# A change to a kernel

A Trainium2 kernel in raw Bass. Each change is traced through the code before it is run; then its result is given, and at the end why.

## The inputs

From the reference program:

~~~python
kernel_name = 'mk_gnn_resnorm_d1_gnn_r64_0eac73'
_drawn_inputs = setup_inputs
def setup_inputs(seed: int=0):
    np.random.seed(seed)
    _w = jnp.asarray
    def _rec_inputs():
        import jax
        import jax.numpy as jnp
        _gk = jax.random.key(seed)
        x = -0.000202 + 1 * jax.random.normal(jax.random.fold_in(_gk, 1), (100000, 128), jnp.float32)
        src = jax.random.randint(jax.random.fold_in(_gk, 2), (50000,), 0, 100000, jnp.int32)
        dst = jnp.minimum((100000 * jax.random.uniform(jax.random.fold_in(_gk, 3), (50000,)) ** 2.0).astype(jnp.int32), 99999)
        _o = jnp.argsort(dst, stable=True)
        src = src[_o]
        dst = dst[_o]
        return (x, src, dst)
    x, src, dst = _rec_inputs()
    def _L0_gnn_setup():
        import jax, jax.numpy as jnp
        import numpy as np
        N_NODES = 50000
        N_EDGES = 12500
        IN_CH = 128
        OUT_CH = 128
        key = jax.random.key(seed)
        k1, k2, k3, k4 = jax.random.split(key, 4)
        x = jax.random.normal(k1, (N_NODES, IN_CH), dtype=jnp.float32)
        edge_index = jax.random.randint(k2, (2, N_EDGES), 0, N_NODES, dtype=jnp.int64)
        W = jax.random.normal(k3, (OUT_CH, IN_CH), dtype=jnp.float32) / np.sqrt(IN_CH)
        b = jax.random.normal(k4, (OUT_CH,), dtype=jnp.float32) * 0.01
        agg_weight = jnp.ones((1,), dtype=jnp.float32)
        return {'x': x, 'edge_index': edge_index, 'W': W, 'b': b, 'agg_weight': agg_weight}
    _L0_gnn_all = _L0_gnn_setup()
    _L0_gnn_in = {k: v for k, v in _L0_gnn_all.items() if k in ('W', 'b', 'agg_weight')}
    del _L0_gnn_all
    return {'x': x, 'src': src, 'dst': dst, 'L0_gnn_W': _L0_gnn_in['W'], 'L0_gnn_b': _L0_gnn_in['b'], 'L0_gnn_agg_weight': _L0_gnn_in['agg_weight']}
def setup_inputs(seed=0):
    import zlib
    import numpy as np
    out = dict(_drawn_inputs(seed))
    spreads = {}
    factors = {'L0_gnn_b': 8.0}
    for name, (base, spread) in spreads.items():
        noise = np.random.default_rng([zlib.crc32(name.encode()), seed]).standard_normal(out[name].shape)
        drawn = base * np.exp(spread * noise) if base else spread * noise
        out[name] = jnp.asarray(drawn.astype(out[name].dtype))
    for name, factor in factors.items():
        out[name] = (out[name] * factor).astype(out[name].dtype)
    return out
~~~

## The kernel

This version passes the check below. Parts that the changes do not touch are left out, as marked.

~~~python
import concourse.bass as bass
from concourse import mybir
from contextlib import ExitStack
def gnn_resnorm_kernel(nc, x, src, dst, W, b, agg_weight, hi_scratch, out, most=128):
    f32, i32 = mybir.dt.float32, mybir.dt.int32
    bf16, f16 = mybir.dt.bfloat16, mybir.dt.float16
    ALU, ACT, AX = mybir.AluOpType, mybir.ActivationFunctionType, mybir.AxisListType.X
    P = 128
    N, D = x.shape
    E = src.shape[0]
    GN = 4 * P
    G = N // GN
    PL = (N - G * GN) // 4
    GA = G + 1
    NP = GA // 2
    NB = 5 * NP
    TAIL = 64
    FIRST = [-(-2 * GN * k // 5) for k in range(6)]
    WIN = [(FIRST[k] - TAIL) % GN for k in range(5)]
    WIDTH = [FIRST[k + 1] - FIRST[k] + TAIL for k in range(5)]
    SW = max(WIDTH) + max(WIDTH) % 2
    TAIL_FROM = 2 * GN - 5 * TAIL
    LO = 16
    LO_BITS = 4
    HI = 64
    NS = HI * LO // 2
    C = -(-E // P)
    BC = 16
    B = -(-C // BC)
    CA = B * BC
    KB = 4
    PAD = 1 << 17
    FULL = 1 << 30
    RING = 8
    R = 4
    RX = 8
    EPS = 1e-5
    assert NS >= NB and 1 << LO_BITS == LO and CA <= KB * P and GA % R == 0 and GN == 512 and NB <= 512 and N <= 1 << 17
    ctx = ExitStack()
    with ctx:
        def sb(name, shape, dt=f32):
            return ctx.enter_context(nc.sbuf_tensor(name, shape, dt))
        def sem(name):
            return ctx.enter_context(nc.semaphore(name))
        def at_least(eng, s, count):
            if not isinstance(count, int) or count > 0:
                eng.wait_ge(s, count)
        ones = sb("ones", [P, P])
        ident = sb("ident", [P, P])
# ... lines 50 to 52 left out
        not_earlier = sb("not_earlier", [P, 4, P], bf16)
        iota_nb = sb("iota_nb", [P, NB], f16)
        iota_win = sb("iota_win", [P, 2 * GN])
        iota_hi = sb("iota_hi", [P, HI, BC], bf16)
        part = sb("part", [P, 1])
        ones_deg = sb("ones_deg", [P, P], bf16)
        eps = sb("eps", [P, 1])
        w_sb = sb("w_sb", [P, P])
        wT = sb("wT", [P, P])
        b_bc = sb("b_bc", [P, D])
        aw = sb("aw", [P, 1])
# ... lines 64 to 66 left out
        b3 = sb("b3", [P, D], bf16)
        src_rows = sb("src_rows", [P, KB, P], i32)
        dst_rows = sb("dst_rows", [P, KB, P], i32)
# ... lines 70 to 73 left out
        chunk = sb("chunk", [P, KB, P], i32)
        bucket = sb("bucket", [P, KB, P], i32)
        word1 = sb("word1", [P, KB, P], i32)
        word2 = sb("word2", [P, KB, P], i32)
        hi_rows = sb("hi_rows", [P, KB, P], bf16)
        turn = sb("turn", [P, 5, KB, P])
        t_col = sb("t_col", [P, KB * P])
        hi_col = sb("hi_col", [P, KB * P], bf16)
        lo_col = sb("lo_col", [P, KB * P], bf16)
        w1_col = sb("w1_col", [P, KB * P])
        ratio_col = sb("ratio_col", [P, KB * P])
        w2_col = sb("w2_col", [P, KB * P])
        src_col = sb("src_col", [P, KB * P])
        dst_col = sb("dst_col", [P, KB * P])
# ... lines 88 to 106 left out
        turned = turn[:].rearrange("p a k r -> p (a k r)")
        tab1, tab2 = turned[:, 0:NB], turned[:, NB:2 * NB]
        emp, low4 = (turned[:, i * NB:(i + 1) * NB].bitcast(i32) for i in (2, 3))
        tabi = sb("tabi", [P, NB], i32)
        tabq = sb("tabq", [P, NB], i32)
        table = sb("table", [P, NB, 2], i32)
        now = sb("now", [P, RX // 2, 5, 2], i32)
        xg = sb("xg", [P, RX // 2, 5, D])
        with ExitStack() as sorting:
            def sort_sb(name, shape, dt):
                return sorting.enter_context(nc.sbuf_tensor(name, shape, dt))
            oh_lo = sort_sb("oh_lo", [P, B, LO, BC], bf16)
            oh_hi = sort_sb("oh_hi", [P, B, HI, BC], bf16)
            hi_row = sort_sb("hi_row", [P, 2, BC * P], bf16)
            oh_hiT = sort_sb("oh_hiT", [P, 2, BC * P], bf16)
            same_hi = sort_sb("same_hi", [P, 2, 4, P], bf16)
# ... lines 123 to 131 left out
        aggT = sb("aggT", [P, 2, GN])
        deg = sb("deg", [P, 2, GN], bf16)
# ... lines 134 to 152 left out
        bank = [ctx.enter_context(nc.psum_tensor(f"bank{i}", [P, 512], f32)) for i in range(8)]
        TABLES = bank[0:2]
        PREFIX = bank[2:4]
        SORT = bank[4:6]
        SAME = bank[6:8]
        AGG, OUT, DEG = bank[0:2], bank[2:4], bank[4:6]
        pT, pM, pR, pC = (bank[i][:, 0:P] for i in range(4))
        s_fill = sem("s_fill")
        s_const = sem("s_const")
        s_made = sem("s_made")
        s_edges = sem("s_edges")
        s_w = sem("s_w")
        s_bp = sem("s_bp")
        s_rows = sem("s_rows")
        s_cols = sem("s_cols")
        s_cvt = sem("s_cvt")
        s_scratch = sem("s_scratch")
        s_ohk = sem("s_ohk")
        s_hist = sem("s_hist")
        s_excess = sem("s_excess")
# ... lines 173 to 187 left out
        s_own = sem("s_own")
# ... lines 189 to 206 left out
        s_h = sem("s_h")
# ... lines 208 to 232 left out
        def lagging(first, second):
            for k in range(B):
                first(k, k % 2, lambda lo, hi, k=k: second(k - 1, 1 - k % 2, lo, hi) if k else None)
            second(B - 1, (B - 1) % 2, 0, C - (B - 1) * BC)
        def rounds(eng, stages):
            def step(stage, many, v):
                g = many * (SPAN * R) + v
                pair = many * (SPAN * R // 2) + v // 2
                turns = many * SPAN + v // R
                pair_turns = many * (SPAN * R // RX) + v // RX
                stage(g, v % R, turns, pair, v % RX // 2, pair_turns)
            def static(i):
                for stage, lag in stages:
                    if 0 <= i - lag < GA:
                        step(stage, 0, i - lag)
            for i in range(SPAN * R):
                static(i)
            with eng.Fori(1, (GA // R - 1) // SPAN) as many:
                for u in range(SPAN * R):
                    for stage, lag in stages:
                        step(stage, many, u - lag)
            for i in range(GA - R, GA + max(lag for _, lag in stages)):
                static(i)
        SPAN = 4
# ... lines 257 to 259 left out
        def _(sp):
            sp.wait_ge(s_fill, 2)
            full = E // (P * P)
            r = (E - full * P * P) // P
            done = (full * P + r) * P
            for rows, arr in ((src_rows, src), (dst_rows, dst)):
                sp.dma_start(rows[:, 0:full, :], arr[0:full * P * P].rearrange("(k r p) -> r k p", r=P, p=P)
                             ).then_inc(s_edges, 16)
                sp.dma_start(rows[0:r, full, :], arr[full * P * P:done].rearrange("(r p) -> r p", p=P)
                             ).then_inc(s_edges, 16)
                sp.dma_start(rows[r:r + 1, full, 0:E - done], arr[done:E].rearrange("(r p) -> r p", r=1)
                             ).then_inc(s_edges, 16)
            sp.dma_start(w_sb[:], W).then_inc(s_w, 16)
            sp.dma_start(b_bc[:], b.rearrange("(o d) -> o d", o=1).broadcast_to([P, D])).then_inc(s_w, 16)
            sp.dma_start(aw[:], agg_weight.rearrange("(o d) -> o d", o=1).broadcast_to([P, 1])).then_inc(s_w, 16)
            sp.wait_ge(s_rows, 1)
            sp.dma_start(hi_scratch.rearrange("(k r p) -> r k p", r=P, p=P), hi_rows[:]).then_inc(s_scratch, 16)
            sp.wait_ge(s_scratch, 16)
            def load_rows(k):
                at_least(sp, s_hiT, k - 1)
                sp.dma_start(hi_row[:, k % 2], hi_scratch[k * (BC * P):(k + 1) * (BC * P)].rearrange(
                    "(o n) -> o n", o=1).broadcast_to([P, BC * P])).then_inc(s_hrow[k % 2], 16)
            load_rows(0)
            load_rows(1)
            sp.wait_ge(s_excess, 1)
            sp.dma_start(excess_row[:].rearrange("o (h c) -> o h c", h=HI), excess[:]).then_inc(s_excess_row, 16)
            sp.wait_ge(s_spill, 2)
            sp.dma_start(spilled[:], spill_row[:, 0:NS].rearrange("o (h c) -> o h c", h=HI)).then_inc(s_spilled, 16)
            for k in range(2, B):
                load_rows(k)
# ... lines 290 to 296 left out
                def pass_group(g, rows, p):
                    sp.wait_ge(z_store, g * 16 + 16)
                    sp.dma_start(h[0:p, 0], rows).then_inc(z_h, 16)
                    sp.wait_ge(z_norm, g + 1)
                    sp.dma_start(rows, h[0:p, 0]).then_inc(z_store, 16)
# ... lines 302 to 307 left out
                def load(g, u, n, pair, m, mn):
                    at_least(sp, s_h, g - R + 1)
                    if isinstance(g, int) and g == G:
                        sp.dma_start(xt[0:PL, u], x[G * GN:N, :].rearrange("(p j) d -> p j d", j=4)).then_inc(s_x[u], 16)
                    else:
                        sp.dma_start(xt[:, u], x[bass.ds(g * GN, GN), :].rearrange("(p j) d -> p j d", j=4)
                                     ).then_inc(s_x[u], 16)
                def store(g, u, n, pair, m, mn):
                    sp.wait_ge(s_y, 4 * g + 4)
                    if isinstance(g, int) and g == G:
                        sp.dma_start(out[G * GN:N, :].rearrange("(p j) d -> p j d", j=4), y[0:PL, u]).then_inc(s_st[u], 16)
                    else:
                        sp.dma_start(out[bass.ds(g * GN, GN), :].rearrange("(p j) d -> p j d", j=4), y[:, u]
                                     ).then_inc(s_st[u], 16)
# ... lines 322 to 325 left out
        def _(pool):
            nc.gpsimd.memset(src_rows[:], PAD).then_inc(s_fill, 1)
            nc.gpsimd.memset(dst_rows[:], PAD).then_inc(s_fill, 1)
            nc.gpsimd.memset(ones[:], 1.0).then_inc(s_made, 1)
            nc.gpsimd.iota(iota_hi[:], [[1, HI], [0, BC]], base=0, channel_multiplier=0,
                           allow_small_or_imprecise_dtypes=True).then_inc(s_const, 1)
            nc.gpsimd.iota(part[:], [[0, 1]], base=0, channel_multiplier=1,
                           allow_small_or_imprecise_dtypes=True).then_inc(s_const, 1)
            pool.wait_ge(s_made, 1)
            nc.gpsimd.affine_select(out=ident[:], in_=ones[:], compare_op=ALU.is_equal, fill=0.0, base=0,
                                    pattern=[[-1, P]], channel_multiplier=1).then_inc(s_const, 1)
            nc.gpsimd.affine_select(out=earlier[:], in_=ones[:], compare_op=ALU.is_gt, fill=0.0, base=0,
                                    pattern=[[-1, P]], channel_multiplier=1).then_inc(s_const, 1)
            nc.gpsimd.affine_select(out=later[:], in_=ones[:], compare_op=ALU.is_gt, fill=0.0, base=0,
                                    pattern=[[1, P]], channel_multiplier=-1).then_inc(s_const, 1)
            nc.gpsimd.iota(iota_nb[:], [[1, NB]], base=0, channel_multiplier=0,
                           allow_small_or_imprecise_dtypes=True).then_inc(s_const, 1)
            nc.gpsimd.iota(iota_win[:].rearrange("p (a n) -> p a n", a=2), [[0, 2], [1, GN]], base=0, channel_multiplier=0,
                           allow_small_or_imprecise_dtypes=True).then_inc(s_const, 1)
            nc.gpsimd.memset(eps[:], EPS).then_inc(s_const, 1)
            nc.gpsimd.memset(ones_deg[:], 1.0).then_inc(s_const, 1)
            nc.gpsimd.memset(zero_row[:], 0.0).then_inc(s_const, 1)
            nc.gpsimd.memset(origin[:], 0.0).then_inc(s_const, 1)
            nc.gpsimd.memset(before_now[:], 0.0).then_inc(s_const, 1)
            nc.gpsimd.memset(b3[:], 0.0).then_inc(s_const, 1)
            pool.wait_ge(s_const, 13)
            pool.wait_ge(s_cvt, 8)
            nc.gpsimd.tensor_copy(src_idx[:], src_col[:]).then_inc(z_init, 1)
            nc.gpsimd.tensor_copy(dst_idx[:], dst_col[:]).then_inc(z_init, 1)
            nc.gpsimd.memset(xg[:], 0.0).then_inc(s_clean, 1)
            pool.wait_ge(s_over, 1)
            flag = pool.value_load(over[0:1, 0:1], min_val=0, max_val=1)
            last_node = pool.to_reg(N - 1)
            with pool.If(flag):
                pool.wait_ge(s_place, C)
                nc.gpsimd.memset(xg1[:], 0.0).then_inc(z_init, 1)
                nc.gpsimd.memset(hg[:], 0.0).then_inc(z_init, 1)
                pool.wait_ge(z_seed, 16)
                pool.wait_ge(z_init, 4)
                with pool.Fori(0, C) as c:
                    pool.wait_ge(z_now, 2 * c + 2)
                    pool.nop(nofuse=True)
                    nc.gpsimd.indirect_dma_start(
                        out=xg1[:], out_offset=None, in_=x, in_offset=bass.IndirectOffsetOnAxis(ap=now_dst[:], axis=0),
                        bounds_check=last_node, oob_is_err=False).then_inc(z_xg, 16)
                    nc.gpsimd.indirect_dma_start(
                        out=hg[:], out_offset=None, in_=out, in_offset=bass.IndirectOffsetOnAxis(ap=now_src[:], axis=0),
                        bounds_check=last_node, oob_is_err=False).then_inc(z_hg, 16)
                    pool.wait_ge(z_hnew, c + 1)
                    pool.nop(nofuse=True)
                    nc.gpsimd.indirect_dma_start(
                        out=out, out_offset=bass.IndirectOffsetOnAxis(ap=widx[:], axis=0), in_=msg[:], in_offset=None,
                        bounds_check=last_node, oob_is_err=False).then_inc(z_scat, 16)
                    pool.wait_ge(z_scat, c * 16 + 16)
                    pool.nop(nofuse=True)
            with pool.Else():
                pool.wait_ge(s_clean, 1)
                def gather(g, u, n, pair, m, mn):
                    if u % 2 == 0:
                        pool.wait_ge(s_idx, pair + 1)
                        pool.nop(nofuse=True)
                    for k, landed in ((0, s_g0), (1, s_g12), (2, s_g12)) if u % 2 == 0 else ((3, s_g34), (4, s_g34)):
                        nc.gpsimd.indirect_dma_start(
                            out=xg[:, m, k], out_offset=None, in_=x,
                            in_offset=bass.IndirectOffsetOnAxis(ap=now[:, m, k, 0:1], axis=0),
                            bounds_check=last_node, oob_is_err=False).then_inc(landed[m], 16)
                rounds(pool, [(gather, 0)])
        @block.tensor
        def _(pe):
            pe.wait_ge(s_const, 4)
            pe.wait_ge(s_w, 48)
            nc.tensor.transpose(bank[7][:, 0:P], w_sb[:], ident[:]).then_inc(s_cols, 1)
            pe.wait_ge(s_rows, 7)
            for j, rows in enumerate((turn[:, 0], turn[:, 1], turn[:, 2], word1[:].bitcast(f32), turn[:, 3],
                                      turn[:, 4], word2[:].bitcast(f32))):
                for k in range(KB):
                    last = nc.tensor.transpose(bank[j][:, k * P:(k + 1) * P], rows[:, k, :], ident[:])
                last.then_inc(s_cols, 1)
            pe.wait_ge(s_cvt, 8)
            for k in range(B):
                pe.wait_ge(s_ohk, k + 1)
                for i in range(BC):
                    last = nc.tensor.matmul(SORT[0][0:HI, 0:LO], oh_hi[:, k, :, i], oh_lo[:, k, :, i],
                                            start=(k == 0 and i == 0), stop=(k == B - 1 and i == BC - 1),
                                            skip_group_check=True)
            last.then_inc(s_hist, 1)
            pe.wait_ge(s_mx, 1)
            nc.tensor.transpose(SORT[1][0:1, 0:HI], most_hi[:], ident[0:HI, 0:HI]).then_inc(s_mxT, 1)
            pe.wait_ge(s_zero, 1)
            def count(k, q, place_some):
                hot = lambda i: oh_hiT[:, q, i * P:(i + 1) * P]
                def prefix():
                    at_least(pe, s_bnow, k - 1)
                    for i in range(BC):
                        left = BC - i
                        nc.tensor.matmul(PREFIX[q][0:HI, (i + 1) * LO:(BC + 1) * LO].rearrange("h (c l) -> h c l", l=LO),
                                         oh_hi[:, k, :, i], oh_lo[:, k, :, i].unsqueeze(1).broadcast_to([P, left, LO]),
                                         start=(i == 0), stop=False, skip_group_check=True)
                    if k:
                        pe.wait_ge(s_bnow, k)
                        carried = before_now[:, 1 - q, BC * LO:(BC + 1) * LO]
                    else:
                        pe.wait_ge(s_origin, 2)
                        carried = origin[:]
                    nc.tensor.matmul(PREFIX[q][0:HI, 0:(BC + 1) * LO].rearrange("h (c l) -> h c l", l=LO),
                                     ident_bf[:, 0:HI], carried.unsqueeze(1).broadcast_to([P, BC + 1, LO]),
                                     start=False, stop=True, skip_group_check=True).then_inc(s_prefix, 1)
                def same(c):
                    at_least(pe, s_samec, k * 4 + (c - 1))
                    nc.tensor.matmul(SAME[c % 2][:], ident_bf[:], not_earlier[:].rearrange("p c e -> p (c e)"),
                                     start=True, stop=False, skip_group_check=True)
                    for j in range(4):
                        last = nc.tensor.matmul(SAME[c % 2][:, j * P:(j + 1) * P], hot(4 * c + j), hot(4 * c + j),
                                                start=False, stop=True, skip_group_check=True)
                    last.then_inc(s_same, 1)
                def add(c):
                    pe.wait_ge(s_samec, k * 4 + (c + 1))
                    for j in range(4):
                        i = 4 * c + j
                        ranks = SORT[q][:, i * LO:(i + 1) * LO]
                        nc.tensor.matmul(ranks, hot(i), before_now[:, q, i * LO:(i + 1) * LO], start=True, stop=False,
                                         skip_group_check=True)
                        last = nc.tensor.matmul(ranks, same_hi[:, c % 2, j], oh_lo[:, k, :, i], start=False, stop=True,
                                                skip_group_check=True)
                    return last
                prefix()
                pe.wait_ge(s_hiT, k + 1)
                same(0)
                same(1)
                place_some(0, 4)
                pe.wait_ge(s_bnow, k + 1)
                at_least(pe, s_own, k - 1)
                add(0)
                same(2)
                add(1)
                same(3)
                place_some(4, 8)
                add(2)
                add(3).then_inc(s_q, 1)
                place_some(8, BC)
            def place(k, q, lo, hi):
                for i in range(lo, hi):
                    pe.wait_ge(s_oh, k * (2 * BC) + (2 * i + 2))
                    pe.wait_ge(s_oh2, k * BC + (i + 1))
                    for w, hot in ((0, oh_s1[:, i % RING]), (1, oh_s2[:, i % RING])):
                        last = nc.tensor.matmul(TABLES[w][:, 0:NB], hot, oh_t[:, i % RING], start=(k == 0 and i == 0),
                                                stop=False, skip_group_check=True)
                    last.then_inc(s_place, 1)
# ... lines 474 to 487 left out
            with pe.Else():
                pe.wait_ge(s_dec, 2)
                def aggregate(g, u, n, pair, m, mn):
# ... lines 491 to 508 left out
                    for of_deg in (False, True):
                        for i, (ring, half, k, lo, hi) in enumerate(parts):
# ... lines 511 to 514 left out
                            else:
                                nc.tensor.matmul(AGG[q][:, at:at + hi - lo], xg[:, ring, k], sel[:, half, k, lo:hi],
                                                 start=(i == 0), stop=(i == len(parts) - 1), skip_group_check=True)
                    last.then_inc(s_agg, 1)
                def project(g, u, n, pair, m, mn):
                    pe.wait_ge(s_aggc, 2 * g + 2)
                    at_least(pe, s_h, g - 1)
                    q = u % 2
                    for j in range(4):
                        nodes = slice(j * P, (j + 1) * P)
                        nc.tensor.matmul(OUT[q][:, nodes], aggT[:, q, nodes], wT[:], start=(j == 0), stop=False,
                                         skip_group_check=True)
                        last = nc.tensor.matmul(OUT[q][:, nodes], deg[:, q, nodes], b3[:], start=False, stop=True,
                                                skip_group_check=True)
                    last.then_inc(s_out, 1)
                rounds(pe, [(aggregate, 0), (project, 1)])
        @block.vector
        def _(dve):
            step_no = [0]
            def after(ins):
                step_no[0] += 1
                ins.then_inc(s_bp, 1)
                dve.wait_ge(s_bp, step_no[0])
            V = nc.vector
            LSR, LSL, AND, OR, XOR = (ALU.logical_shift_right, ALU.logical_shift_left, ALU.bitwise_and,
                                      ALU.bitwise_or, ALU.bitwise_xor)
            dve.wait_ge(s_edges, 96)
            V.tensor_scalar(e0[:], src_rows[:], 3, 7, AND, LSL)
            after(V.tensor_scalar(e1[:], src_rows[:], 2, P - 1, LSR, AND))
            V.tensor_scalar(e2[:], src_rows[:], GN, None, AND)
# ... lines 545 to 553 left out
            V.tensor_scalar(e0[:], bucket[:], LO_BITS, None, LSR)
            after(V.tensor_scalar(e1[:], bucket[:], LO - 1, None, AND))
            V.tensor_copy(hi_rows[:], e0[:]).then_inc(s_rows, 1)
            V.tensor_copy(turn[:, 0], chunk[:]).then_inc(s_rows, 1)
            V.tensor_copy(turn[:, 1], e0[:]).then_inc(s_rows, 1)
            V.tensor_copy(turn[:, 2], e1[:]).then_inc(s_rows, 1)
            dve.wait_ge(s_rows, 4)
            V.tensor_scalar(e2[:], dst_rows[:], 4, 16, LSR, LSL)
            after(V.tensor_scalar(e0[:], pos[:], 16, None, LSL))
            V.tensor_scalar(word1[:], e2[:], FULL, None, OR)
            V.tensor_scalar(e1[:], dst_rows[:], 15, 25, AND, LSL)
            after(V.tensor_scalar(e0[:], e0[:], FULL, None, OR))
            V.tensor_tensor(word2[:], e0[:], e1[:], OR).then_inc(s_rows, 1)
            V.tensor_copy(turn[:, 3], src_rows[:]).then_inc(s_rows, 1)
            V.tensor_copy(turn[:, 4], dst_rows[:]).then_inc(s_rows, 1)
            dve.wait_ge(s_cols, 8)
            V.tensor_copy(w1_col[:], bank[3][:]).then_inc(s_cvt, 1)
            V.tensor_copy(hi_col[:], bank[1][:]).then_inc(s_cvt, 1)
            V.tensor_copy(lo_col[:], bank[2][:]).then_inc(s_cvt, 1)
            dve.wait_ge(s_cvt, 8)
            dve.wait_ge(s_const, 13)
            for k in range(B):
                cols = slice(k * BC, (k + 1) * BC)
                V.tensor_tensor(oh_lo[:, k], lo_col[:, cols].unsqueeze(1).broadcast_to([P, LO, BC]),
                                iota_hi[:, 0:LO], ALU.is_equal)
                V.tensor_tensor(oh_hi[:, k], hi_col[:, cols].unsqueeze(1).broadcast_to([P, HI, BC]),
                                iota_hi[:], ALU.is_equal).then_inc(s_ohk, 1)
            V.tensor_copy(ident_bf[:], ident[:])
            V.tensor_scalar(not_earlier[:], later[:].unsqueeze(1).broadcast_to([P, 4, P]), -1.0, None, ALU.add
                            ).then_inc(s_zero, 1)
            V.memset(spill_row[:, 0:1], 0.0).then_inc(s_spill, 1)
            after(V.reciprocal(ratio_col[:], w1_col[:]))
            V.tensor_tensor(ratio_col[:], w2_col[:], ratio_col[:], ALU.mult).then_inc(s_zero, 1)
            dve.wait_ge(s_hist, 1)
            after(V.tensor_copy(counts[:], SORT[0][0:HI, 0:LO]))
            heads, tails = (counts[:].rearrange("h (c two) -> h c two", two=2)[:, :, i] for i in range(2))
            V.scalar_tensor_tensor(excess[:], heads, -float(P), tails, ALU.add, ALU.add).then_inc(s_excess, 1)
            dve.wait_ge(s_excess_row, 16)
            V.tensor_tensor_scan(spill_row[:, 1:NS + 1], excess_row[:], zero_row[:], 0.0, ALU.add, ALU.max
# ... lines 593 to 595 left out
            V.tensor_copy(origins[:, :, 0], spilled[:]).then_inc(s_origin, 1)
            V.tensor_tensor(origins[:, :, 1], spilled[:], heads, ALU.add).then_inc(s_origin, 1)
            after(V.tensor_tensor(head_end[:], spilled[:], heads, ALU.add))
            V.tensor_reduce(most_hi[:], head_end[:], AX, ALU.max).then_inc(s_mx, 1)
            def rank(k, q, hots_some):
                dve.wait_ge(s_hrow[q], 16 * (k // 2) + 16)
                at_least(dve, s_q, k - 1)
                V.tensor_scalar(oh_hiT[:, q], hi_row[:, q], part[:], None, ALU.is_equal).then_inc(s_hiT, 1)
                hots_some(0, BC)
                dve.wait_ge(s_q, k + 1)
                V.tensor_tensor(own[:], SORT[q][:, 0:BC * LO].rearrange("p (c l) -> p c l", l=LO),
                                oh_lo[:, k].rearrange("p l c -> p c l"), ALU.mult).then_inc(s_own, 1)
                dve.wait_ge(s_own, k + 1)
                V.tensor_reduce(place_at[:], own[:], AX, ALU.add).then_inc(s_place_at, 1)
                dve.wait_ge(s_place_at, k + 1)
                V.tensor_scalar(beyond[:], place_at[:], float(P), None, ALU.is_ge).then_inc(s_beyond, 1)
                dve.wait_ge(s_beyond, k + 1)
                V.scalar_tensor_tensor(slot[:, q], beyond[:], -float(P), place_at[:], ALU.mult, ALU.add).then_inc(s_slot, 1)
                V.tensor_tensor(t_now[:, q], beyond[:], t_col[:, k * BC:(k + 1) * BC], ALU.add).then_inc(s_slot, 1)
            def spread(k, q, lo, hi):
                dve.wait_ge(s_slot, 2 * k + 2)
                for i in range(lo, hi):
                    at_least(dve, s_place, k * BC + (i - RING + 1))
                    V.tensor_scalar(oh_s1[:, i % RING], iota_nb[:, 0:P], slot[:, q, i:i + 1],
                                    w1_col[:, k * BC + i:k * BC + i + 1], ALU.is_equal, ALU.mult).then_inc(s_oh, 1)
                    V.tensor_scalar(oh_t[:, i % RING], iota_nb[:], t_now[:, q, i:i + 1], None, ALU.is_equal).then_inc(s_oh, 1)
            dve.wait_ge(s_mxT, 1)
            after(V.tensor_reduce(most_all[:], SORT[1][0:1, 0:HI], AX, ALU.max))
            V.tensor_scalar(over[:], most_all[:], float(most), None, ALU.is_gt).then_inc(s_over, 1)
            lagging(rank, spread)
            after(V.tensor_copy(b_parts[:, 0], b_bc[0:3]))
# ... lines 627 to 638 left out
            V.tensor_scalar(emp, i1, FULL, FULL, XOR, AND)
            V.tensor_scalar(low4, i2, 15 << 25, 25, AND, LSR)
            after(V.tensor_scalar(tabi[:], i1, 8191 << 16, 12, AND, LSR))
            after(V.tensor_tensor(low4, low4, emp, OR))
            after(V.tensor_tensor(table[:, :, 0], tabi[:], low4, OR))
            after(V.tensor_scalar(emp, emp, 20, None, LSR))
            after(V.tensor_scalar(tabq[:], i2, (GN - 1) << 16, 16, AND, LSR))
            after(V.tensor_tensor(table[:, :, 1], tabq[:], emp, OR))
            flag = dve.value_load(over[0:1, 0:1], min_val=0, max_val=1)
            with dve.If(flag):
                dve.wait_ge(z_init, 4)
                after(V.tensor_scalar(baw[:], b_bc[:], aw[:], None, ALU.mult))
                with dve.Fori(0, C) as c:
                    mine = src_col[:, bass.ds(c, 1)]
                    V.tensor_copy(now_dst[:], dst_idx[:, bass.ds(c, 1)]).then_inc(z_now, 1)
                    V.tensor_copy(now_src[:], src_idx[:, bass.ds(c, 1)]).then_inc(z_now, 1)
                    dve.wait_ge(z_pT, c + 1)
                    V.tensor_copy(xgT[:], pT).then_inc(z_xgT, 1)
                    V.tensor_scalar(diag[:], ident[:], mine, None, ALU.mult).then_inc(z_xgT, 1)
                    dve.wait_ge(z_msg_ps, c + 1)
                    V.scalar_tensor_tensor(msg[:], pM, aw[:], baw[:], ALU.mult, ALU.add).then_inc(z_msg, 1)
                    V.tensor_scalar(eq[:], pR, mine, None, ALU.is_equal).then_inc(z_eq, 1)
                    dve.wait_ge(z_eq, c + 1)
                    V.scalar_tensor_tensor(junk[:], eq[:], 1.0, earlier[:], ALU.mult, ALU.mult,
# ... lines 663 to 694 left out
            with dve.Else():
                def fetch(g, u, n, pair, m, mn):
                    if u % 2 == 0:
                        at_least(dve, s_agg, g - (RX - 2))
                        V.tensor_copy(now[:, m].rearrange("p k w -> p (k w)"),
                                      table[:, bass.ds(pair * 5, 5)].rearrange("p k w -> p (k w)")).then_inc(s_idx, 1)
                def select(g, u, n, pair, m, mn):
                    if u % 2 == 0:
                        dve.wait_ge(s_idx, pair + 1)
                        at_least(dve, s_agg, g - (R - 2))
                    for k in (0, 1, 2) if u % 2 == 0 else (3, 4):
                        V.tensor_scalar(sel[:, u // 2, k, 0:WIDTH[k]], iota_win[:, WIN[k]:WIN[k] + WIDTH[k]],
                                        now[:, m, k, 1:2], None, ALU.is_equal).then_inc(s_sel, 1)
                def add_x(g, u, n, pair, m, mn):
                    dve.wait_ge(s_out, g + 1)
                    dve.wait_ge(s_x[u], 16 * n + 16)
                    at_least(dve, s_y, 4 * g - 4 * R + 4)
                    V.scalar_tensor_tensor(h[:, u].rearrange("p j d -> p (j d)"), OUT[u % 2][:], aw[:],
                                           xt[:, u].rearrange("p j d -> p (j d)"), ALU.mult, ALU.add).then_inc(s_h, 1)
                def moments(g, u, n, pair, m, mn):
                    dve.wait_ge(s_h, g + 1)
                    for j in range(4):
                        V.bn_stats(stats[:, u, j], h[:, u, j]).then_inc(s_stats, 1)
                def combine(g, u, n, pair, m, mn):
                    dve.wait_ge(s_stats, 4 * g + 4)
                    dve.nop(nofuse=True)
                    for j in range(4):
                        V.bn_aggr(mv[:, u, j], stats[:, u, j]).then_inc(s_mv, 1)
                def invert(g, u, n, pair, m, mn):
                    dve.wait_ge(s_std, g + 1)
                    V.reciprocal(rstd[:, u], std[:, u]).then_inc(s_rstd, 1)
                def recentre(g, u, n, pair, m, mn):
                    dve.wait_ge(s_rstd, 2 * g + 1)
                    V.scalar_tensor_tensor(shift[:, u], mv[:, u, :, 0], -1.0, rstd[:, u], ALU.mult, ALU.mult
                                           ).then_inc(s_rstd, 1)
                rounds(dve, [(fetch, 0), (add_x, 6), (select, 3), (moments, 6), (invert, 7), (combine, 6),
                             (recentre, 7)])
        @block.scalar
        def _(act):
            act.wait_ge(s_cols, 8)
            nc.scalar.copy(wT[:], bank[7][:, 0:P]).then_inc(s_cvt, 1)
            for column, turned_back in ((src_col, bank[4]), (dst_col, bank[5]), (t_col, bank[0]), (w2_col, bank[6])):
                nc.scalar.copy(column[:], turned_back[:]).then_inc(s_cvt, 1)
            def clip(k, q, scale_some):
                act.wait_ge(s_prefix, k + 1)
                at_least(act, s_q, k - 1)
                nc.scalar.copy(before_now[0:HI, q], PREFIX[q][0:HI, 0:(BC + 1) * LO]).then_inc(s_bnow, 1)
                def same(c):
                    act.wait_ge(s_same, k * 4 + (c + 1))
                    nc.scalar.activation(same_hi[:, c % 2].rearrange("p j e -> p (j e)"), SAME[c % 2][:], ACT.Relu
                                         ).then_inc(s_samec, 1)
                scale_some(0, 4)
                same(0)
                same(1)
                scale_some(4, 8)
                same(2)
                same(3)
                scale_some(8, BC)
            def second_word(k, q, lo, hi):
                for i in range(lo, hi):
                    act.wait_ge(s_oh, k * (2 * BC) + (2 * i + 1))
                    at_least(act, s_place, k * BC + (i - RING + 1))
                    nc.scalar.activation(oh_s2[:, i % RING], oh_s1[:, i % RING], ACT.Copy, scale=ratio_col[:, k * BC + i:k * BC + i + 1]
                                         ).then_inc(s_oh2, 1)
            act.wait_ge(s_zero, 2)
            lagging(clip, second_word)
            act.wait_ge(s_over, 1)
            flag = act.value_load(over[0:1, 0:1], min_val=0, max_val=1)
            with act.If(flag):
                def root(p, g):
                    act.wait_ge(z_var, 5 * g + 5)
                    nc.scalar.activation(st[0:p, 3, :], st[0:p, 0, :], ACT.Sqrt).then_inc(z_std, 1)
                with act.Fori(0, G) as g:
                    root(P, g)
                root(PL, G)
            with act.Else():
                def keep_sums(g, u, n, pair, m, mn):
                    act.wait_ge(s_agg, g + 1)
                    at_least(act, s_out, g - 1)
                    nc.scalar.copy(aggT[:, u % 2], AGG[u % 2][:]).then_inc(s_aggc, 1)
                    nc.scalar.copy(deg[:, u % 2], DEG[u % 2][:]).then_inc(s_aggc, 1)
                def spread_of(g, u, n, pair, m, mn):
                    act.wait_ge(s_mv, 4 * g + 4)
                    nc.scalar.activation(std[:, u], mv[:, u, :, 1], ACT.Sqrt, bias=eps[:]).then_inc(s_std, 1)
                def normalise(g, u, n, pair, m, mn):
                    act.wait_ge(s_rstd, 2 * g + 2)
                    at_least(act, s_st[u], 16 * n)
                    for j in range(4):
                        nc.scalar.activation(y[:, u, j], h[:, u, j], ACT.Identity, bias=shift[:, u, j:j + 1],
                                             scale=rstd[:, u, j:j + 1]).then_inc(s_y, 1)
                rounds(act, [(keep_sums, 0), (spread_of, 2), (normalise, 3)])
_INS = ['x', 'src', 'dst', 'L0_gnn_W', 'L0_gnn_b', 'L0_gnn_agg_weight']
def kernel(**inputs):
# ... lines 788 to 793 left out
    for name in _INS:
        a = _np.ascontiguousarray(inputs[name])
        arrays[f"in_{name}"] = a
        args.append(nc.dram_tensor(f"in_{name}", a.shape, _mybir.dt.from_np(a.dtype), kind="ExternalInput").ap())
    slots = 4 * 128 * 128
    args.append(nc.dram_tensor("hi_scratch", (slots,), _mybir.dt.bfloat16, kind="Internal").ap())
    args.append(nc.dram_tensor("out_0", inputs['x'].shape, _mybir.dt.float32, kind="ExternalOutput").ap())
# ... lines 801 to 804 left out
~~~

## The check

Each version is built for the chip and then run in the instruction-level simulator with its race detector on. The run must end, and the outputs must be finite and agree with the reference within bounds. A version can fail by a data race, a semaphore race, a deadlock, NaN or inf, wrong values, a read of memory that it has not written, or a refusal by the build. The simulator fills memory that was never written with NaN and refuses most reads of bytes that still belong to an earlier tile. The race detector takes semaphore waits and drains, with what follows from them, as order. Queue order serves between TensorE's matmuls and transposes, except in the row-tile case below; on another engine it does not order a compute instruction's write after an earlier compute instruction's read, whatever the distance. It also counts as data races, when nothing orders them, two engines on one PSUM bank and 32-partition quadrant, reads included; two matmuls from different row tiles of one tiling mode into one bank and quadrant; and two Pool instructions in which different Q7 cores both read or both write the same 16 partitions, the cores being counted from each operand's start partition. A wait on an engine's compute instruction covers its earlier compute instructions. Most reads of SBUF or PSUM bytes last written under another tensor's name are refused, padding included.

## Change 1, to the kernel above

~~~diff
--- before.py
+++ after.py
@@ -53,7 +53,7 @@
         not_earlier = sb("not_earlier", [P, 4, P], bf16)
         iota_nb = sb("iota_nb", [P, NB], f16)
         iota_win = sb("iota_win", [P, 2 * GN])
-        iota_hi = sb("iota_hi", [P, HI, BC], bf16)
+        iota_hi = sb("iota_hi", [P, HI], bf16)
         part = sb("part", [P, 1])
         ones_deg = sb("ones_deg", [P, P], bf16)
         eps = sb("eps", [P, 1])
@@ -115,8 +115,8 @@
         with ExitStack() as sorting:
             def sort_sb(name, shape, dt):
                 return sorting.enter_context(nc.sbuf_tensor(name, shape, dt))
-            oh_lo = sort_sb("oh_lo", [P, B, LO, BC], bf16)
-            oh_hi = sort_sb("oh_hi", [P, B, HI, BC], bf16)
+            oh_lo = sort_sb("oh_lo", [P, B, BC, LO], bf16)
+            oh_hi = sort_sb("oh_hi", [P, B, BC, HI], bf16)
             hi_row = sort_sb("hi_row", [P, 2, BC * P], bf16)
             oh_hiT = sort_sb("oh_hiT", [P, 2, BC * P], bf16)
             same_hi = sort_sb("same_hi", [P, 2, 4, P], bf16)
@@ -155,12 +155,13 @@
         PREFIX = bank[2:4]
         SORT = bank[4:6]
         SAME = bank[6:8]
-        AGG, OUT, DEG = bank[0:2], bank[2:4], bank[4:6]
+        AGG, OUT, DEG = bank[0:2], bank[2:4] + bank[6:8], bank[4:6]
         pT, pM, pR, pC = (bank[i][:, 0:P] for i in range(4))
         s_fill = sem("s_fill")
         s_const = sem("s_const")
         s_made = sem("s_made")
-        s_edges = sem("s_edges")
+        s_src = sem("s_src")
+        s_dst = sem("s_dst")
         s_w = sem("s_w")
         s_bp = sem("s_bp")
         s_rows = sem("s_rows")
@@ -262,13 +263,13 @@
             full = E // (P * P)
             r = (E - full * P * P) // P
             done = (full * P + r) * P
-            for rows, arr in ((src_rows, src), (dst_rows, dst)):
+            for rows, arr, landed in ((src_rows, src, s_src), (dst_rows, dst, s_dst)):
                 sp.dma_start(rows[:, 0:full, :], arr[0:full * P * P].rearrange("(k r p) -> r k p", r=P, p=P)
-                             ).then_inc(s_edges, 16)
+                             ).then_inc(landed, 16)
                 sp.dma_start(rows[0:r, full, :], arr[full * P * P:done].rearrange("(r p) -> r p", p=P)
-                             ).then_inc(s_edges, 16)
+                             ).then_inc(landed, 16)
                 sp.dma_start(rows[r:r + 1, full, 0:E - done], arr[done:E].rearrange("(r p) -> r p", r=1)
-                             ).then_inc(s_edges, 16)
+                             ).then_inc(landed, 16)
             sp.dma_start(w_sb[:], W).then_inc(s_w, 16)
             sp.dma_start(b_bc[:], b.rearrange("(o d) -> o d", o=1).broadcast_to([P, D])).then_inc(s_w, 16)
             sp.dma_start(aw[:], agg_weight.rearrange("(o d) -> o d", o=1).broadcast_to([P, 1])).then_inc(s_w, 16)
@@ -327,7 +328,7 @@
             nc.gpsimd.memset(src_rows[:], PAD).then_inc(s_fill, 1)
             nc.gpsimd.memset(dst_rows[:], PAD).then_inc(s_fill, 1)
             nc.gpsimd.memset(ones[:], 1.0).then_inc(s_made, 1)
-            nc.gpsimd.iota(iota_hi[:], [[1, HI], [0, BC]], base=0, channel_multiplier=0,
+            nc.gpsimd.iota(iota_hi[:], [[1, HI]], base=0, channel_multiplier=0,
                            allow_small_or_imprecise_dtypes=True).then_inc(s_const, 1)
             nc.gpsimd.iota(part[:], [[0, 1]], base=0, channel_multiplier=1,
                            allow_small_or_imprecise_dtypes=True).then_inc(s_const, 1)
@@ -387,31 +388,37 @@
                     for k, landed in ((0, s_g0), (1, s_g12), (2, s_g12)) if u % 2 == 0 else ((3, s_g34), (4, s_g34)):
                         nc.gpsimd.indirect_dma_start(
                             out=xg[:, m, k], out_offset=None, in_=x,
-                            in_offset=bass.IndirectOffsetOnAxis(ap=now[:, m, k, 0:1], axis=0),
-                            bounds_check=last_node, oob_is_err=False).then_inc(landed[m], 16)
+                            in_offset=bass.IndirectOffsetOnAxis(ap=now[:, m, k, 0:1], axis=0)).then_inc(landed[m], 16)
                 rounds(pool, [(gather, 0)])
         @block.tensor
         def _(pe):
             pe.wait_ge(s_const, 4)
             pe.wait_ge(s_w, 48)
             nc.tensor.transpose(bank[7][:, 0:P], w_sb[:], ident[:]).then_inc(s_cols, 1)
-            pe.wait_ge(s_rows, 7)
-            for j, rows in enumerate((turn[:, 0], turn[:, 1], turn[:, 2], word1[:].bitcast(f32), turn[:, 3],
-                                      turn[:, 4], word2[:].bitcast(f32))):
+            def turn_rows(to, rows):
                 for k in range(KB):
-                    last = nc.tensor.transpose(bank[j][:, k * P:(k + 1) * P], rows[:, k, :], ident[:])
+                    last = nc.tensor.transpose(to[:, k * P:(k + 1) * P], rows[:, k, :], ident[:])
                 last.then_inc(s_cols, 1)
-            pe.wait_ge(s_cvt, 8)
+            pe.wait_ge(s_rows, 3)
+            turn_rows(bank[1], turn[:, 1])
+            turn_rows(bank[2], turn[:, 2])
             for k in range(B):
                 pe.wait_ge(s_ohk, k + 1)
                 for i in range(BC):
-                    last = nc.tensor.matmul(SORT[0][0:HI, 0:LO], oh_hi[:, k, :, i], oh_lo[:, k, :, i],
+                    last = nc.tensor.matmul(SORT[0][0:HI, 0:LO], oh_hi[:, k, i], oh_lo[:, k, i],
                                             start=(k == 0 and i == 0), stop=(k == B - 1 and i == BC - 1),
                                             skip_group_check=True)
             last.then_inc(s_hist, 1)
+            pe.wait_ge(s_rows, 7)
+            turn_rows(bank[0], turn[:, 0])
+            turn_rows(bank[3], word1[:].bitcast(f32))
+            turn_rows(bank[2], word2[:].bitcast(f32))
+            turn_rows(bank[6], turn[:, 3])
+            turn_rows(bank[1], turn[:, 4])
             pe.wait_ge(s_mx, 1)
             nc.tensor.transpose(SORT[1][0:1, 0:HI], most_hi[:], ident[0:HI, 0:HI]).then_inc(s_mxT, 1)
             pe.wait_ge(s_zero, 1)
+            pe.wait_ge(s_cvt, 8)
             def count(k, q, place_some):
                 hot = lambda i: oh_hiT[:, q, i * P:(i + 1) * P]
                 def prefix():
@@ -419,7 +426,7 @@
                     for i in range(BC):
                         left = BC - i
                         nc.tensor.matmul(PREFIX[q][0:HI, (i + 1) * LO:(BC + 1) * LO].rearrange("h (c l) -> h c l", l=LO),
-                                         oh_hi[:, k, :, i], oh_lo[:, k, :, i].unsqueeze(1).broadcast_to([P, left, LO]),
+                                         oh_hi[:, k, i], oh_lo[:, k, i].unsqueeze(1).broadcast_to([P, left, LO]),
                                          start=(i == 0), stop=False, skip_group_check=True)
                     if k:
                         pe.wait_ge(s_bnow, k)
@@ -445,7 +452,7 @@
                         ranks = SORT[q][:, i * LO:(i + 1) * LO]
                         nc.tensor.matmul(ranks, hot(i), before_now[:, q, i * LO:(i + 1) * LO], start=True, stop=False,
                                          skip_group_check=True)
-                        last = nc.tensor.matmul(ranks, same_hi[:, c % 2, j], oh_lo[:, k, :, i], start=False, stop=True,
+                        last = nc.tensor.matmul(ranks, same_hi[:, c % 2, j], oh_lo[:, k, i], start=False, stop=True,
                                                 skip_group_check=True)
                     return last
                 prefix()
@@ -518,13 +525,13 @@
                     last.then_inc(s_agg, 1)
                 def project(g, u, n, pair, m, mn):
                     pe.wait_ge(s_aggc, 2 * g + 2)
-                    at_least(pe, s_h, g - 1)
+                    at_least(pe, s_h, g - 3)
                     q = u % 2
                     for j in range(4):
                         nodes = slice(j * P, (j + 1) * P)
-                        nc.tensor.matmul(OUT[q][:, nodes], aggT[:, q, nodes], wT[:], start=(j == 0), stop=False,
+                        nc.tensor.matmul(OUT[u][:, nodes], aggT[:, q, nodes], wT[:], start=(j == 0), stop=False,
                                          skip_group_check=True)
-                        last = nc.tensor.matmul(OUT[q][:, nodes], deg[:, q, nodes], b3[:], start=False, stop=True,
+                        last = nc.tensor.matmul(OUT[u][:, nodes], deg[:, q, nodes], b3[:], start=False, stop=True,
                                                 skip_group_check=True)
                     last.then_inc(s_out, 1)
                 rounds(pe, [(aggregate, 0), (project, 1)])
@@ -538,7 +545,7 @@
             V = nc.vector
             LSR, LSL, AND, OR, XOR = (ALU.logical_shift_right, ALU.logical_shift_left, ALU.bitwise_and,
                                       ALU.bitwise_or, ALU.bitwise_xor)
-            dve.wait_ge(s_edges, 96)
+            dve.wait_ge(s_src, 48)
             V.tensor_scalar(e0[:], src_rows[:], 3, 7, AND, LSL)
             after(V.tensor_scalar(e1[:], src_rows[:], 2, P - 1, LSR, AND))
             V.tensor_scalar(e2[:], src_rows[:], GN, None, AND)
@@ -554,10 +561,21 @@
             V.tensor_scalar(e0[:], bucket[:], LO_BITS, None, LSR)
             after(V.tensor_scalar(e1[:], bucket[:], LO - 1, None, AND))
             V.tensor_copy(hi_rows[:], e0[:]).then_inc(s_rows, 1)
-            V.tensor_copy(turn[:, 0], chunk[:]).then_inc(s_rows, 1)
             V.tensor_copy(turn[:, 1], e0[:]).then_inc(s_rows, 1)
             V.tensor_copy(turn[:, 2], e1[:]).then_inc(s_rows, 1)
-            dve.wait_ge(s_rows, 4)
+            V.tensor_copy(turn[:, 0], chunk[:]).then_inc(s_rows, 1)
+            dve.wait_ge(s_cols, 3)
+            V.tensor_copy(hi_col[:], bank[1][:]).then_inc(s_cvt, 1)
+            V.tensor_copy(lo_col[:], bank[2][:]).then_inc(s_cvt, 1)
+            dve.wait_ge(s_cvt, 2)
+            dve.wait_ge(s_const, 13)
+            for k in range(B):
+                cols = slice(k * BC, (k + 1) * BC)
+                V.tensor_tensor(oh_lo[:, k], lo_col[:, cols].unsqueeze(2).broadcast_to([P, BC, LO]),
+                                iota_hi[:, 0:LO].unsqueeze(1).broadcast_to([P, BC, LO]), ALU.is_equal)
+                V.tensor_tensor(oh_hi[:, k], hi_col[:, cols].unsqueeze(2).broadcast_to([P, BC, HI]),
+                                iota_hi[:].unsqueeze(1).broadcast_to([P, BC, HI]), ALU.is_equal).then_inc(s_ohk, 1)
+            dve.wait_ge(s_dst, 48)
             V.tensor_scalar(e2[:], dst_rows[:], 4, 16, LSR, LSL)
             after(V.tensor_scalar(e0[:], pos[:], 16, None, LSL))
             V.tensor_scalar(word1[:], e2[:], FULL, None, OR)
@@ -566,22 +584,11 @@
             V.tensor_tensor(word2[:], e0[:], e1[:], OR).then_inc(s_rows, 1)
             V.tensor_copy(turn[:, 3], src_rows[:]).then_inc(s_rows, 1)
             V.tensor_copy(turn[:, 4], dst_rows[:]).then_inc(s_rows, 1)
-            dve.wait_ge(s_cols, 8)
-            V.tensor_copy(w1_col[:], bank[3][:]).then_inc(s_cvt, 1)
-            V.tensor_copy(hi_col[:], bank[1][:]).then_inc(s_cvt, 1)
-            V.tensor_copy(lo_col[:], bank[2][:]).then_inc(s_cvt, 1)
-            dve.wait_ge(s_cvt, 8)
-            dve.wait_ge(s_const, 13)
-            for k in range(B):
-                cols = slice(k * BC, (k + 1) * BC)
-                V.tensor_tensor(oh_lo[:, k], lo_col[:, cols].unsqueeze(1).broadcast_to([P, LO, BC]),
-                                iota_hi[:, 0:LO], ALU.is_equal)
-                V.tensor_tensor(oh_hi[:, k], hi_col[:, cols].unsqueeze(1).broadcast_to([P, HI, BC]),
-                                iota_hi[:], ALU.is_equal).then_inc(s_ohk, 1)
             V.tensor_copy(ident_bf[:], ident[:])
             V.tensor_scalar(not_earlier[:], later[:].unsqueeze(1).broadcast_to([P, 4, P]), -1.0, None, ALU.add
                             ).then_inc(s_zero, 1)
             V.memset(spill_row[:, 0:1], 0.0).then_inc(s_spill, 1)
+            dve.wait_ge(s_cvt, 8)
             after(V.reciprocal(ratio_col[:], w1_col[:]))
             V.tensor_tensor(ratio_col[:], w2_col[:], ratio_col[:], ALU.mult).then_inc(s_zero, 1)
             dve.wait_ge(s_hist, 1)
@@ -604,7 +611,7 @@
                 hots_some(0, BC)
                 dve.wait_ge(s_q, k + 1)
                 V.tensor_tensor(own[:], SORT[q][:, 0:BC * LO].rearrange("p (c l) -> p c l", l=LO),
-                                oh_lo[:, k].rearrange("p l c -> p c l"), ALU.mult).then_inc(s_own, 1)
+                                oh_lo[:, k], ALU.mult).then_inc(s_own, 1)
                 dve.wait_ge(s_own, k + 1)
                 V.tensor_reduce(place_at[:], own[:], AX, ALU.add).then_inc(s_place_at, 1)
                 dve.wait_ge(s_place_at, k + 1)
@@ -639,8 +646,9 @@
             V.tensor_scalar(emp, i1, FULL, FULL, XOR, AND)
             V.tensor_scalar(low4, i2, 15 << 25, 25, AND, LSR)
             after(V.tensor_scalar(tabi[:], i1, 8191 << 16, 12, AND, LSR))
-            after(V.tensor_tensor(low4, low4, emp, OR))
-            after(V.tensor_tensor(table[:, :, 0], tabi[:], low4, OR))
+            after(V.tensor_tensor(low4, low4, tabi[:], OR))
+            after(V.tensor_scalar(tabi[:], emp, 30, None, LSR))
+            after(V.scalar_tensor_tensor(table[:, :, 0], tabi[:], part[:], low4, ALU.mult, ALU.add))
             after(V.tensor_scalar(emp, emp, 20, None, LSR))
             after(V.tensor_scalar(tabq[:], i2, (GN - 1) << 16, 16, AND, LSR))
             after(V.tensor_tensor(table[:, :, 1], tabq[:], emp, OR))
@@ -709,7 +717,7 @@
                     dve.wait_ge(s_out, g + 1)
                     dve.wait_ge(s_x[u], 16 * n + 16)
                     at_least(dve, s_y, 4 * g - 4 * R + 4)
-                    V.scalar_tensor_tensor(h[:, u].rearrange("p j d -> p (j d)"), OUT[u % 2][:], aw[:],
+                    V.scalar_tensor_tensor(h[:, u].rearrange("p j d -> p (j d)"), OUT[u][:], aw[:],
                                            xt[:, u].rearrange("p j d -> p (j d)"), ALU.mult, ALU.add).then_inc(s_h, 1)
                 def moments(g, u, n, pair, m, mn):
                     dve.wait_ge(s_h, g + 1)
@@ -727,14 +735,16 @@
                     dve.wait_ge(s_rstd, 2 * g + 1)
                     V.scalar_tensor_tensor(shift[:, u], mv[:, u, :, 0], -1.0, rstd[:, u], ALU.mult, ALU.mult
                                            ).then_inc(s_rstd, 1)
-                rounds(dve, [(fetch, 0), (add_x, 6), (select, 3), (moments, 6), (invert, 7), (combine, 6),
-                             (recentre, 7)])
+                rounds(dve, [(fetch, 0), (add_x, 8), (select, 3), (moments, 8), (invert, 9), (combine, 8),
+                             (recentre, 9)])
         @block.scalar
         def _(act):
-            act.wait_ge(s_cols, 8)
+            act.wait_ge(s_cols, 1)
             nc.scalar.copy(wT[:], bank[7][:, 0:P]).then_inc(s_cvt, 1)
-            for column, turned_back in ((src_col, bank[4]), (dst_col, bank[5]), (t_col, bank[0]), (w2_col, bank[6])):
-                nc.scalar.copy(column[:], turned_back[:]).then_inc(s_cvt, 1)
+            for turned_back, (column, turned) in enumerate(((t_col, bank[0]), (w1_col, bank[3]), (w2_col, bank[2]),
+                                                            (src_col, bank[6]), (dst_col, bank[1]))):
+                act.wait_ge(s_cols, 4 + turned_back)
+                nc.scalar.copy(column[:], turned[:]).then_inc(s_cvt, 1)
             def clip(k, q, scale_some):
                 act.wait_ge(s_prefix, k + 1)
                 at_least(act, s_q, k - 1)
~~~

### Trace

1. The diff, hunk by hunk.
- `iota_hi` becomes [P, 64]. `oh_lo` and `oh_hi` become [P, B, BC, LO] and [P, B, BC, HI].
- `OUT` becomes banks 2, 3, 6, 7. `s_edges` splits into `s_src` and `s_dst`, three DMAs each.
- The iota pattern shrinks. The aggregate gather loses its bounds check.
- PE turns rows 1 and 2 first (banks 1, 2), forms the histogram, then turns the other five into banks 0, 3, 2, 6, 1. Its `s_cvt` wait of 8 moves later.
- Matmul operands become `oh_hi[:, k, i]` and `oh_lo[:, k, i]`.
- `project` uses `OUT[u]` and waits for `s_h` at `g - 3`.
- DVE waits for `s_src`, reorders the turn copies, converts `hi_col` and `lo_col` early, waits for `s_cvt` 2, and builds the one-hots before the words. The wait `s_rows` 4 goes.
- The empty slots of `table` get the partition index. `add_x`, `moments` and `combine` lag 8; `invert` and `recentre` lag 9.
- ACT starts at `s_cols` 1 and copies each column, `w1_col` included, at its own threshold.

2. The sizes: E = 50000 gives C = 391, BC = 16, B = 25. N = 100000 gives G = 195, GA = 196, NP = 98, NB = 490. The layout hunks only permute the free axes. `lo_col[:, cols].unsqueeze(2)` broadcasts to [P, 16, 16], and the iota row broadcasts the same way. `oh_hi[:, k, i]` is a contiguous [P, 64]. In `own`, the PSUM side was already viewed as (c l), which `oh_lo[:, k]` now matches. Values up to 63 are exact in bf16. The shapes agree.

3. Is the loading of edges still complete? Three DMAs of 16 each make `s_src` 48, and likewise `s_dst` 48. Each wait requires the full sum. The first printed use of `dst_rows` on DVE follows `dve.wait_ge(s_dst, 48)`. Lines 545 to 553 are left out.

4. Does removing `dve.wait_ge(s_rows, 4)` expose `e0`, `e1`, `e2` to overwriting while read? The readers are `hi_rows` and `turn[:, 1]` (e0) and `turn[:, 2]` (e1), increments 1 to 3 of `s_rows`. PE passes `s_rows` 3 before turning, and DVE then passes `dve.wait_ge(s_cols, 3)`. That chain orders those reads before the new writes.

5. Count `s_cvt`. ACT's first copy is `nc.scalar.copy(wT[:], bank[7][:, 0:P]).then_inc(s_cvt, 1)`, now guarded only by `act.wait_ge(s_cols, 1)`. DVE issues `V.tensor_copy(hi_col[:], ...).then_inc(s_cvt, 1)`, then `lo_col` likewise, then `dve.wait_ge(s_cvt, 2)`. Which two increments meet that wait?
The other ACT copies need `s_cols` 4 or more, which PE reaches only after `s_ohk` 25, so they are excluded. Three increments remain: wT, hi, lo.
Nothing makes wT later than DVE's pair: PE's first turn precedes turns 2 and 3, so ACT may copy at any time from then on. With wT already done, the value is 1 before `hi_col` and 2 when `hi_col` ends. The wait passes on {wT, hi} with `lo_col` possibly in flight. If ACT is late, it passes on {hi, lo}.

6. Does something else close it? After the wait, only `dve.wait_ge(s_const, 13)` stands before the first one-hot, and it counts Pool increments, unrelated to `lo_col`. The first one-hot reads `lo_col[:, cols]`, written by the immediately preceding DVE instruction. The Trainium skill's page "VectorE: DVE Perf Modes" says the pipeline drain does not make a same-engine read after write safe and that a semaphore is needed. So no line closes this: the wait can be met by different increments, and the read of `lo_col` behind it is also unordered when wT counts.

7. The other uses of `s_cvt` require 8: wT, hi, lo, t, w1, w2, src, dst. That is every increment, so those waits are unambiguous. ACT thresholds 4 to 8 match PE's order: bank 0, 3, 2, 6, 1. Before rewriting banks 2 and 1, PE has waited for `s_ohk` 25, and that DVE instruction covers the earlier `hi_col` and `lo_col` copies. The banks are safe.

8. Can the new prologue deadlock? PE needs `s_rows` 3, then `s_ohk` 1 to 25, then `s_rows` 7. DVE issues the one-hots and then `word2`, `turn[:, 3]`, `turn[:, 4]`: `hi_rows`, three turns and these make 7. Its wait for `s_cvt` 8 comes after, and PE then supplies all turns. No cycle.

9. Gather without bounds check: an empty slot gives `emp` = FULL, shifted by 30 to 1, times `part` plus `low4` = 0, hence row p below 128. A filled slot gives 0 plus its index, below 2^17 and exact in fp32. `part` is written by Pool under `s_const` 13. The second word keeps 1024 for empties, which matches no window value. `tabi` is reused only after an `after`. For padding edges, the chunk code is left out.

10. `OUT` ring: `project(4)` reuses bank 2 and waits for `s_h` 1, i.e. `add_x(0)`; `project(100)` waits for 97, i.e. `add_x(96)`; `project(195)` waits for 192. Banks 6 and 7 held SAME; PE's last `add` waited for every `s_samec`, so ACT's reads are over.

11. Lags: at DVE step i, `add_x(i - 8)` needs `project(i - 8)`, which needs `add_x(i - 12)`, issued at step i - 4. `fetch(i)` needs `aggregate(i - 7)`, whose selects ran at step i - 4, or i - 3 if the next pair's chunk is used. `invert(i - 9)` needs `combine(i - 9)`, issued at step i - 1. The prologue of 16 steps covers lag 9. Part of `aggregate` is left out; no printed cycle appears.

12. Ranking: the fault met first is `dve.wait_ge(s_cvt, 2)`, a partial threshold on a semaphore that ACT and DVE both increment without order. The ambiguity exists on every schedule at the wait itself; the unordered read of `lo_col` comes just after it, and only if wT landed first. A semaphore race is the forecast, with a data race on `lo_col` as the near alternative.

Verdict before the run: it fails with a semaphore race (chance of passing: 6 in 100).

### Result

The version failed with a semaphore race.

~~~text
SemaphoreRace: DVE (I-6092) waits for semaphore $109 s_cvt >= 2, which can be met by Activation (I-8973) (incremented it to 1), DVE (I-6089) (incremented it to 2) and also by DVE (I-6089) (incremented it to 2), DVE (I-6090) (incremented it to 3): on hardware the wait may pass after either.
~~~

## Trying a fix

Step 5 found it: `s_cvt` reaches 2 through Activation I-8973 (`wT`) with DVE I-6089 (`hi_col`); the message's alternative is I-6089 with I-6090 (`lo_col`). The wait must require all three. A threshold of 3 does so and also orders `lo_col`, without a new semaphore.

~~~diff
--- before.py
+++ after.py
@@ -568,5 +568,5 @@
             V.tensor_copy(hi_col[:], bank[1][:]).then_inc(s_cvt, 1)
             V.tensor_copy(lo_col[:], bank[2][:]).then_inc(s_cvt, 1)
-            dve.wait_ge(s_cvt, 2)
+            dve.wait_ge(s_cvt, 3)
             dve.wait_ge(s_const, 13)
             for k in range(B):
~~~

Only `wT`, `hi_col` and `lo_col` can come before this wait ends; the other five ACT copies need `s_cols` 4, behind `s_ohk` 25. So 3 has one meaning, and the final count of 8 stays. The new dependence on `wT` needs `s_w` 48 and `s_cols` 1, which `s_cols` 3 already implies, so no cycle appears. The remaining risk is a later fault that this one hid, in the unchecked gathers, the lags or the left-out lines. Chance of passing: 86 in 100.

The patched version passed the check.

The pass confirms that 3 has one meaning on `s_cvt`; it was not run on a chip. The fault is cured with more order than needed: DVE now also waits for ACT's copy of `wT`, and that overlap is given up. "The wait must require all three" holds only for the shared semaphore; the one-hots need just `hi_col` and `lo_col`, which a semaphore of their own would cover.

## Why change 1 failed

The rule for this wait, on a semaphore whose increments are all 1, is that an increment which it did not count must be ordered after the wait, or after the increments it counted. Where the wait counts `hi_col` and `lo_col`, the copy of `wT` is ordered after neither. Before the change every printed wait on `s_cvt` was for 8, the sum of every increment, so no subset could meet one.

On a chip, the first one-hot reads `lo_col` right after I-6090 writes it. The Trainium skill's page "VectorE: DVE Perf Modes" says the drain does not make a same-engine read after write safe, so stale columns are possible (not run).

The trace in hindsight. Step 5 decided it: it excluded the other ACT copies and found {wT, hi} against {hi, lo}. Step 6 found no closing line. Both hold.

Steps 3, 9 and 11 rested partly on left-out lines. The patched version passed with the bank, lag and gather hunks in place, so the check found no fault in them together; the run proves none of them alone.

To carry over. When a change adds a partial-count wait on a semaphore whose increments are all of one size, as on `s_cvt`, list every increment of the semaphore that the wait does not count; unless each is ordered after the wait, or after the increments that the wait counts, the wait does not name its producers.
